# A change to a kernel

A Trainium2 kernel in raw Bass. Each change is traced through the code before it is run; then its result is given, and at the end why.

## The inputs

From the reference program:

~~~python
kernel_name = 'mk_conv_preact_d1_conv_nchw512_a931c7'
_drawn_inputs = setup_inputs
def setup_inputs(seed: int = 0):
    np.random.seed(seed)
    _w = jnp.asarray
    def _rec_inputs():
        import jax
        import jax.numpy as jnp
        _gk = jax.random.key(seed)
        x = -7.109e-05 + 0.9999 * jax.random.normal(jax.random.fold_in(_gk, 1), (8, 512, 128, 128), jnp.float32)
        return x
    x = _rec_inputs()
    def _L0_conv_setup():
        import jax, jax.numpy as jnp
        import numpy as np
        GROUPS = 32
        C = 512
        CG = C // GROUPS
        B, H, W = (8, 128, 128)
        EPS = 1e-05
        def _gn(x, w, b):
            m = jnp.mean(x, axis=(2, 3), keepdims=True)
            v = jnp.mean((x - m) ** 2, axis=(2, 3), keepdims=True)
            xn = (x - m) * jax.lax.rsqrt(v + EPS)
            return xn * w[None, :, None, None] + b[None, :, None, None]
        def _conv1x1(x, w, b):
            return jnp.einsum('nchw,oc->nohw', x, w) + b[None, :, None, None]
        key = jax.random.key(seed)
        ks = jax.random.split(key, 12)
        s = lambda k, shape: jax.random.normal(k, shape, dtype=jnp.float32) * 0.05
        return {'x': jax.random.normal(ks[0], (B, C, H, W), dtype=jnp.float32), 'w_cc': s(ks[1], (CG, 2 * CG)), 'b_cc': s(ks[2], (CG,)), 'gn1_w': jnp.ones((CG,), jnp.float32), 'gn1_b': jnp.zeros((CG,), jnp.float32), 'w_s1': s(ks[3], (CG, CG)), 'b_s1': s(ks[4], (CG,)), 'w_ph': s(ks[5], (CG, CG)), 'b_ph': s(ks[6], (CG,)), 'w_pw': s(ks[7], (CG, CG)), 'b_pw': s(ks[8], (CG,)), 'w_s3': s(ks[9], (CG, CG, 3, 3)), 'b_s3': s(ks[10], (CG,)), 'gn2_w': jnp.ones((CG,), jnp.float32), 'gn2_b': jnp.zeros((CG,), jnp.float32)}
    _L0_conv_all = _L0_conv_setup()
    _L0_conv_in = {k: v for k, v in _L0_conv_all.items() if k in ('w_cc', 'b_cc', 'gn1_w', 'gn1_b', 'w_s1', 'b_s1', 'w_ph', 'b_ph', 'w_pw', 'b_pw', 'w_s3', 'b_s3', 'gn2_w', 'gn2_b', )}
    del _L0_conv_all
    return {
        "x": x,
        "L0_conv_w_cc": _L0_conv_in["w_cc"],
        "L0_conv_b_cc": _L0_conv_in["b_cc"],
        "L0_conv_gn1_w": _L0_conv_in["gn1_w"],
        "L0_conv_gn1_b": _L0_conv_in["gn1_b"],
        "L0_conv_w_s1": _L0_conv_in["w_s1"],
        "L0_conv_b_s1": _L0_conv_in["b_s1"],
        "L0_conv_w_ph": _L0_conv_in["w_ph"],
        "L0_conv_b_ph": _L0_conv_in["b_ph"],
        "L0_conv_w_pw": _L0_conv_in["w_pw"],
        "L0_conv_b_pw": _L0_conv_in["b_pw"],
        "L0_conv_w_s3": _L0_conv_in["w_s3"],
        "L0_conv_b_s3": _L0_conv_in["b_s3"],
        "L0_conv_gn2_w": _L0_conv_in["gn2_w"],
        "L0_conv_gn2_b": _L0_conv_in["gn2_b"],
    }
def setup_inputs(seed=0):
    import zlib
    import numpy as np
    out = dict(_drawn_inputs(seed))
    spreads = {'L0_conv_gn1_w': (1.0, 0.2),
     'L0_conv_gn1_b': (0.0, 0.8),
     'L0_conv_gn2_w': (1.0, 0.6),
     'L0_conv_gn2_b': (0.0, 0.8)}
    factors = {'L0_conv_w_s1': 22.983,
     'L0_conv_b_s1': 8.0,
     'L0_conv_w_ph': 8.0,
     'L0_conv_b_ph': 8.0,
     'L0_conv_w_pw': 8.0,
     'L0_conv_b_pw': 8.0,
     'L0_conv_b_s3': 64.0}
    for name, (base, spread) in spreads.items():
        noise = np.random.default_rng([zlib.crc32(name.encode()), seed]).standard_normal(out[name].shape)
        drawn = base * np.exp(spread * noise) if base else spread * noise
        out[name] = jnp.asarray(drawn.astype(out[name].dtype))
    for name, factor in factors.items():
        out[name] = (out[name] * factor).astype(out[name].dtype)
    return out
~~~

## The kernel

This version passes the check below. Parts that the changes do not touch are left out, as marked.

~~~python
from contextlib import ExitStack
import concourse.bass as bass
from concourse import mybir
F32 = mybir.dt.float32
BF16 = mybir.dt.bfloat16
ALU = mybir.AluOpType
ACT = mybir.ActivationFunctionType
AX_X = mybir.AxisListType.X
P = 128
N, C, HT, W = 8, 512, 128, 128
CG = 16
RB = P // CG
NB = HT // RB
GROUPS = N * C // CG
PIX = HT * W
WP = W + 2
UNITS = GROUPS // 2
XS = 6
EPS = 1e-5
KW = 3
BB = 4
BANKS = NB // BB
PAIRS = RB // 2
QUAD = 2 * CG
ROW_TILE = P // 2
W_LOADS = 3
LATE = BANKS + 1 + 2 * RB
def conv_attention(nc, x, by_channel, same_channel, row_masks, out):
    x_g = x.rearrange("n (g c) (b r) w -> (n g) r c b w", c=CG, r=RB)
    out_g = out.rearrange("n (g c) (b r) w -> (n g) r c b w", c=CG, r=RB)
    with ExitStack() as ctx:
        def sb(name, shape, dt=F32):
            return ctx.enter_context(nc.sbuf_tensor(name, shape, dt))
        def psum(name, shape):
            return ctx.enter_context(nc.psum_tensor(name, shape, F32))
        def sem(name):
            return ctx.enter_context(nc.semaphore(name))
        xt = sb("xt", [P, XS, 2, NB, W])
        gated = sb("gated", [P, 2, 2, NB + 2, WP])
        sp_buf = sb("sp_buf", [P, 4, NB, W])
        junk = sb("junk", [P, 3, NB * W], BF16)
        weights = sb("weights", [P, by_channel.shape[1]])
        masks = sb("masks", [P, 3, RB])
        mask_pix = sb("mask_pix", [P, RB])
        W_conv = sb("W_conv", [P, KW, P])
        w_part = sb("w_part", [P, 2, KW, P])
        W_s1h = sb("W_s1h", [P, P])
        W_s1w = sb("W_s1w", [P, P])
        W_rows = sb("W_rows", [P, P])
        W_cols = sb("W_cols", [P, P])
        b_pos = sb("b_pos", [P, 2])
        W_ph = sb("W_ph", [P, P])
        W_pw = sb("W_pw", [P, P])
        W_gap = sb("W_gap", [P, P])
        W_gmp = sb("W_gmp", [P, P])
        W_gap_m = sb("W_gap_m", [P, P])
        W_ch_m = sb("W_ch_m", [P, P])
        M_all = sb("M_all", [P, P])
        M_chan = sb("M_chan", [P, P])
        S_chan = sb("S_chan", [P, P])
# ... lines 61 to 64 left out
        W_rows_m = sb("W_rows_m", [P, P])
        W_cols_m = sb("W_cols_m", [P, P])
        mx = sb("mx", [P, 2, 2])
        all_in = sb("all_in", [P, XS, 4])
# ... lines 69 to 80 left out
        consts = sb("consts", [P, 9])
# ... lines 82 to 87 left out
        conv_ps = psum("conv_ps", [P, BANKS, BB, W])
        norm_ps = psum("norm_ps", [P, 512])
        pos_ps = psum("pos_ps", [P, 512])
        gn2_ps = psum("gn2_ps", [P, 512])
        cw_ps = psum("cw_ps", [P, 512])
        w_in = sem("w_in")
        w_dve = sem("w_dve")
        w_pe = sem("w_pe")
        w_pool = sem("w_pool")
        x_in = [[sem(f"x_in{s}{j}") for j in range(2)] for s in range(XS)]
        stored = [sem(f"stored{s}") for s in range(4)]
        sums_done = sem("sums_done")
        tot_done = sem("tot_done")
        mx_done = sem("mx_done")
        mxx_done = sem("mxx_done")
        all_mm = sem("all_mm")
        negm_done = sem("negm_done")
        sq_done = sem("sq_done")
        var_done = sem("var_done")
# ... lines 107 to 130 left out
        final = sem("final")
# ... lines 132 to 137 left out
        kfac_done = sem("kfac_done")
        def row_partitions(r):
            at = QUAD * (r // 2) + r % 2
            return slice(at, QUAD * (r // 2 + 1), 2)
        ROW_ORDER = [r + half for r in range(RB // 2) for half in (0, RB // 2)]
        def later(n, first):
            return not isinstance(n, int) or n >= first
        def real(u):
            return not isinstance(u, int) or 0 <= u < UNITS
        def turns(eng, body):
            for t in range(1 - XS, UNITS + 1):
                body(t, t % XS, t // XS)
        def loads(k, q, d):
            return 16 * RB * (k + (q + d) // XS + 1)
# ... lines 152 to 154 left out
        wcc_rep, wconv_rep, ws1_rep, wph_rep, wpw_rep, vec = [
            weights[:, i:e] for i, e in zip(ends[:-1], ends[1:])]
        wcc_rep = wcc_rep.rearrange("p (s o) -> p s o", s=2)
        wconv_rep = wconv_rep.rearrange("p (kw kh o) -> p kw kh o", kw=KW, kh=3)
        V = {n: vec[:, i:i + 1] for i, n in enumerate(_VECS)}
        LATE_MEAN2 = slice(0, BANKS)
        LATE_VAR2 = slice(BANKS, BANKS + 1)
        MAXIMA = slice(BANKS + 1, LATE)
        EARLY_VAR2 = slice(2, 3)
        EARLY_MEAN2 = slice(3, 3 + BANKS)
        def after_late(t):
            return t + 4
        block = ctx.enter_context(nc.Block())
        @block.sync
        def _(sp):
            sp.dma_start(weights[:, :], by_channel).then_inc(w_in, 16)
            sp.dma_start(S_chan[:, :], same_channel).then_inc(w_in, 16)
            sp.dma_start(masks[:], row_masks).then_inc(w_in, 16)
            def body(t, q, k):
                def group(rows, n):
                    size = CG * PIX
                    at = n * size if isinstance(n, int) else sp.snap(n * size)
                    first = rows[0, 0]
                    return [bass.AP(tensor=first.tensor, offset=at + r * W, ap=[list(d) for d in first.ap])
                            for r in range(RB)]
                def load(v, vs, j):
                    if real(v):
                        come = group(x_g, 2 * v + j)
                        if later(v, XS):
                            sp.wait_ge(final, 2 * (v - XS) + j + 1)
                        for r in ROW_ORDER:
                            sp.dma_start(xt[row_partitions(r), vs, j], come[r]).then_inc(x_in[vs][j], 16)
                def store(u, s, j):
                    if real(u):
                        g = 2 * (s % 2) + j
                        to = group(out_g, 2 * u + j)
                        sp.wait_ge(final, 2 * u + j + 1)
                        for r in ROW_ORDER:
                            sp.dma_start(to[r], sp_buf[row_partitions(r), g]).then_inc(stored[g], 16)
                store(t - 1, (q - 1) % XS, 0)
                store(t - 1, (q - 1) % XS, 1)
                load(t + XS - 1, (q + XS - 1) % XS, 1)
            turns(sp, body)
            for g in range(4):
                sp.wait_ge(stored[g], 16 * RB * (GROUPS // 4))
        @block.gpsimd
        def _(pool):
            nc.gpsimd.memset(M_all[:, :], 1.0 / (CG * PIX)).then_inc(w_pool, 1)
            nc.gpsimd.memset(consts[:, 0:4], -0.5).then_inc(w_pool, 1)
            nc.gpsimd.memset(consts[:, 4:8], EPS).then_inc(w_pool, 1)
            nc.gpsimd.memset(consts[:, 8:9], 1.0).then_inc(w_pool, 1)
            nc.gpsimd.memset(var_e[:], 1.0).then_inc(w_pool, 1)
            nc.gpsimd.memset(all_in[:], 0.0).then_inc(w_pool, 1)
            nc.gpsimd.memset(late_in[:], 0.0).then_inc(w_pool, 1)
            pool.wait_ge(w_pool, 7)
            pool.wait_ge(w_in, 16 * W_LOADS)
            def rstd2_power(u, s, j):
                g = 2 * (s % 2) + j
                n = 2 * u + j
                pool.wait_ge(var2_done, n + 1)
                if later(n, 4):
                    pool.wait_ge(aff2, 2 * (n - 3))
                nc.gpsimd.tensor_tensor(rstd2[:, g:g + 1], var2_e[:, g:g + 1], consts[:, 0:1],
                                        ALU.pow).then_inc(rstd2_done, 1)
            def scaled_row_gate(u, s):
                pool.wait_ge(gates_done, 4 * u + 4)
                if later(u, 2):
                    pool.wait_ge(gp_done, 2 * (u - 1))
                nc.gpsimd.tensor_tensor(gate_hr[:, s % 2], gate_h[:, s % 2],
                                        rstd[:, s, 0:2].unsqueeze(2).to_broadcast([P, 2, NB]),
                                        ALU.mult).then_inc(ghr_done, 1)
            def gate_products(u, s, j):
                d = s % 2
                if j == 0:
                    pool.wait_ge(ghr_done, u + 1)
                if later(u, 2):
                    pool.wait_ge(conv_mm, 8 * (u - 2) + 4 * (j + 1))
                nc.gpsimd.tensor_tensor(gated[:, d, j, 1:1 + NB, 1:1 + W],
                                        gate_w[:, d, j].unsqueeze(1).to_broadcast([P, NB, W]),
                                        gate_hr[:, d, j].unsqueeze(2).to_broadcast([P, NB, W]),
                                        ALU.mult).then_inc(gp_done, 1)
            def fold_columns(u):
                pool.wait_ge(fold4_done, u + 1)
                if later(u, 1):
                    pool.wait_ge(pos_mm, u)
                nc.gpsimd.tensor_tensor(fold2[:], fold4[:, :, 0:2], fold4[:, :, 2:4], ALU.add).then_inc(fold2_done, 1)
            def channel_variance(u, s):
                pool.wait_ge(ch_in, 2 * u + 2)
                if later(u, 1):
                    pool.wait_ge(ch_norm, u)
                nc.gpsimd.tensor_tensor(ch[:, 1], ch[:, 0], ch[:, 0], ALU.subtract).then_inc(ch_var, 1)
                pool.wait_ge(ch_var, 3 * u + 1)
                nc.gpsimd.tensor_tensor(ch[:, 2], ch[:, 1], ch[:, 1], ALU.mult).then_inc(ch_var, 1)
                pool.wait_ge(ch_var, 3 * u + 2)
                if later(u, 1):
                    pool.wait_ge(rstd_done, u)
                nc.gpsimd.tensor_tensor(var_e[:, (s + 1) % 2, 2:4], ch[:, 2], consts[:, 4:6],
                                        ALU.add).then_inc(ch_var, 1)
            def channel_norm(u, s):
                pool.wait_ge(rstd_done, u + 2)
                if later(u, 1):
                    pool.wait_ge(cgate_done, u)
                nc.gpsimd.tensor_tensor(ch[:, 3], ch[:, 1], rstd[:, (s + 1) % XS, 2:4], ALU.mult).then_inc(ch_norm, 1)
            def rstd_power(u, s):
                if real(u):
                    pool.wait_ge(var_done, u + 1)
                if real(u - 1):
                    pool.wait_ge(ch_var, 3 * (u - 1) + 3)
                if later(u, XS):
                    pool.wait_ge(final, 2 * (u - XS) + 2)
                first = 0 if real(u) else 2
                nc.gpsimd.tensor_tensor(rstd[:, s, first:4], var_e[:, s % 2, first:4], consts[:, first:4],
                                        ALU.pow).then_inc(rstd_done, 1)
            def end_factor(u, s):
                pool.wait_ge(cgate_done, u + 1)
                if later(u, XS):
                    pool.wait_ge(final, 2 * (u - XS) + 2)
                nc.gpsimd.tensor_tensor(kfac[:, s], cgate[:, s % 2], rstd[:, s, 0:2], ALU.mult).then_inc(kfac_done, 1)
            def body(t, q, k):
                a, sa = t + 1, (q + 1) % XS
# ... lines 275 to 287 left out
                if real(b):
                    rstd2_power(b, sb_, 0)
                if real(a):
                    channel_variance(a, sa)
                if real(b):
                    rstd2_power(b, sb_, 1)
                if real(c) or real(a):
                    rstd_power(c, sc)
            turns(pool, body)
        @block.scalar
        def _(act):
            act.wait_ge(w_in, 16 * W_LOADS)
            act.wait_ge(w_pool, 7)
            def first_group(v):
                size = 2 * CG * PIX
                at = v * size if isinstance(v, int) else act.snap(v * size)
                first = x_g[0, 0]
                return [bass.AP(tensor=first.tensor, offset=at + r * W, ap=[list(d) for d in first.ap])
                        for r in range(RB)]
            def load(v, vs, come, rows):
                if real(v):
                    if rows[0] == 0 and later(v, XS):
                        act.wait_ge(final, 2 * (v - XS) + 1)
                    for r in rows:
                        act.dma_start(xt[row_partitions(r), vs, 0], come[r]).then_inc(x_in[vs][0], 16)
            def evacuate(u, s, n):
                j, k = n // BANKS, n % BANKS
                g = 2 * (s % 2) + j
                act.wait_ge(conv_mm, 8 * u + n + 1)
                if k == 0:
                    if later(u, 2):
                        act.wait_ge(stored[g], 8 * RB * (u - s % 2))
                sums2 = late_in[:, s % 2, k:k + 1] if j == 0 else early_in[:, s % 2, 1 + k:2 + k]
                nc.scalar.activation(sp_buf[:, g, k * BB:(k + 1) * BB], conv_ps[:, k], ACT.Identity,
                                     bias=V["b_s3"], accum_out=sums2).then_inc(evac, 1)
            def square2(u, s, j):
                g = 2 * (s % 2) + j
                n = 2 * u + j
                if j == 0:
                    act.wait_ge(late_mm, after_late(u))
                    sums2 = gn2_ps[:, LATE_MEAN2]
                else:
                    act.wait_ge(early_mm, u + 1)
                    sums2 = cw_ps[:, EARLY_MEAN2]
                if later(n, 4):
                    act.wait_ge(sig2, n - 3)
                nc.scalar.activation(share2[:, g], sums2, ACT.Copy, scale=-1.0,
                                     accum_out=negm2[:, g:g + 1]).then_inc(negm2_done, 1)
                act.wait_ge(negm2_done, n + 1)
                act.wait_ge(evac, BANKS * (n + 1))
                if later(n, 1):
                    act.wait_ge(sq2_done, n)
                squares = early_in[:, s % 2, 0:1] if j == 0 else late_in[:, (s + 1) % 2, BANKS:BANKS + 1]
                nc.scalar.activation(junk[:, 2], sp_buf[:, g].rearrange("p b w -> p (b w)"), ACT.Square,
                                     bias=negm2[:, g:g + 1], accum_out=squares).then_inc(sq2_done, 1)
            def variance2(u, s, j):
                g = 2 * (s % 2) + j
                n = 2 * u + j
                if j == 0:
                    act.wait_ge(early_mm, u + 1)
                    squares2 = cw_ps[:, EARLY_VAR2]
                else:
                    act.wait_ge(late_mm, after_late(u + 1))
                    squares2 = gn2_ps[:, LATE_VAR2]
                if later(n, 4):
                    act.wait_ge(rstd2_done, n - 3)
                nc.scalar.activation(var2_e[:, g:g + 1], squares2, ACT.Identity,
                                     bias=consts[:, 4:5]).then_inc(var2_done, 1)
            def spatial_gate(u, s, j):
                g = 2 * (s % 2) + j
                n = 2 * u + j
                act.wait_ge(rstd2_done, n + 1)
                if later(n, 4):
                    act.wait_ge(sig2, n - 3)
                nc.scalar.activation(scale2[:, g:g + 1], rstd2[:, g:g + 1], ACT.Copy,
                                     scale=V["gn2_w"]).then_inc(aff2, 1)
                act.wait_ge(aff2, 2 * n + 1)
                nc.scalar.activation(bias2[:, g:g + 1], negm2[:, g:g + 1], ACT.Identity,
                                     scale=scale2[:, g:g + 1], bias=V["gn2_b"]).then_inc(aff2, 1)
                act.wait_ge(aff2, 2 * n + 2)
                act.wait_ge(sq2_done, n + 1)
                flat = sp_buf[:, g].rearrange("p b w -> p (b w)")
                nc.scalar.activation(flat, flat, ACT.Sigmoid, scale=scale2[:, g:g + 1],
                                     bias=bias2[:, g:g + 1]).then_inc(sig2, 1)
            def gate_plus_one(u, s, j):
                flat = sp_buf[:, 2 * (s % 2) + j].rearrange("p b w -> p (b w)")
                act.wait_ge(sig2, 2 * u + j + 1)
                act.wait_ge(kfac_done, u + 1)
                nc.scalar.activation(flat, flat, ACT.Identity, scale=kfac[:, s, j:j + 1],
                                     bias=consts[:, 8:9]).then_inc(one_plus, 1)
            def square1(u, s, j, come):
                if j == 0:
                    act.wait_ge(negm_done, u + 1)
                act.wait_ge(x_in[s][j], come)
                if later(u, 1):
                    act.wait_ge(sq_done, 2 * u + j - 1)
                nc.scalar.activation(junk[:, j], xt[:, s, j].rearrange("p b w -> p (b w)"), ACT.Square,
                                     bias=negm[:, s, j:j + 1], accum_out=all_in[:, (s + 1) % XS, j:j + 1]).then_inc(sq_done, 1)
            def gates(u, s):
                d = s % 2
                pos = pos_ps[:, 0:2 * (NB + W)].rearrange("p (j n) -> p j n", j=2)
                act.wait_ge(pos_mm, u + 1)
                act.wait_ge(rstd_done, u + 1)
                for j in range(2):
                    nc.scalar.activation(gate_h[:, d, j], pos[:, j, 0:NB], ACT.Sigmoid,
                                         scale=rstd[:, s, j:j + 1], bias=b_pos[:, 0:1]).then_inc(gates_done, 1)
                if later(u, 2):
                    act.wait_ge(gp_done, 2 * (u - 1))
                for j in range(2):
                    nc.scalar.activation(gate_w[:, d, j], pos[:, j, NB:NB + W], ACT.Sigmoid,
                                         scale=rstd[:, s, j:j + 1], bias=b_pos[:, 1:2]).then_inc(gates_done, 1)
            def channel_in(u, s):
                act.wait_ge(ch_mm, u + 1)
                if later(u, 1):
                    act.wait_ge(ch_var, 3 * u)
                for j in range(2):
                    nc.scalar.activation(ch[:, 0, j:j + 1], cw_ps[:, j:j + 1], ACT.Identity,
                                         scale=rstd[:, s, j:j + 1], bias=V["b_cc"]).then_inc(ch_in, 1)
            def channel_gate(u, s):
                act.wait_ge(ch_norm, u + 1)
                if later(u, 2):
                    act.wait_ge(kfac_done, u - 1)
                nc.scalar.activation(cgate[:, s % 2], ch[:, 3], ACT.Sigmoid, scale=V["gn1_w"],
                                     bias=V["gn1_b"]).then_inc(cgate_done, 1)
            def body(t, q, k):
                a, sa = t + 1, (q + 1) % XS
                b, sb_ = t - 1, (q - 1) % XS
                c, sc = t + 2, (q + 2) % XS
                v, vs = t + XS - 2, (q + XS - 2) % XS
                come = first_group(v) if real(v) else None
                if real(b):
                    evacuate(b, sb_, 7)
                if real(a):
                    gates(a, sa)
                if real(t):
                    channel_gate(t, q)
                if real(c):
                    square1(c, sc, 0, loads(k, q, 2))
                load(v, vs, come, (0, 4))
                if real(t):
                    evacuate(t, q, 0)
                if real(c):
                    square1(c, sc, 1, loads(k, q, 2))
                load(v, vs, come, (1, 5))
                if real(t):
                    evacuate(t, q, 1)
                if real(b):
                    variance2(b, sb_, 0)
                    square2(b, sb_, 1)
                load(v, vs, come, (2, 6))
                if real(t):
                    evacuate(t, q, 2)
                if real(a):
                    channel_in(a, sa)
                if real(b):
                    spatial_gate(b, sb_, 0)
                load(v, vs, come, (3, 7))
                if real(t):
                    evacuate(t, q, 3)
                    evacuate(t, q, 4)
                if real(t):
                    evacuate(t, q, 5)
                if real(b):
                    variance2(b, sb_, 1)
                if real(t):
                    square2(t, q, 0)
                if real(b):
                    spatial_gate(b, sb_, 1)
                    gate_plus_one(b, sb_, 1)
                if real(t):
                    evacuate(t, q, 6)
            turns(act, body)
        @block.vector
        def _(dve):
            made = [0]
            def link(ins):
                made[0] += 1
                ins.then_inc(w_dve, 1)
                dve.wait_ge(w_dve, made[0])
            dve.wait_ge(w_in, 16 * W_LOADS)
            def expand(dst, rep, mask):
                by_row = mask.rearrange("p (q t) -> p q t", t=2)
                for pair in range(PAIRS):
                    link(nc.vector.tensor_tensor(
                        dst[:, QUAD * pair:QUAD * (pair + 1)].rearrange("p (o t) -> p o t", t=2),
                        rep.unsqueeze(2).to_broadcast([P, CG, 2]),
                        by_row[:, pair].unsqueeze(1).to_broadcast([P, CG, 2]), ALU.mult))
            for kw in range(KW):
                expand(W_conv[:, kw], wconv_rep[:, kw, 1], masks[:, 1])
                for i, kh in enumerate((0, 2)):
                    expand(w_part[:, i, kw], wconv_rep[:, kw, kh], masks[:, kh])
                    link(nc.vector.tensor_tensor(W_conv[:, kw], W_conv[:, kw], w_part[:, i, kw], ALU.add))
            expand(W_s1h[:, :], ws1_rep[:, :], masks[:, 1])
            expand(W_ph[:, :], wph_rep[:, :], masks[:, 1])
            expand(W_pw[:, :], wpw_rep[:, :], masks[:, 1])
            expand(W_gmp[:, :], wcc_rep[:, 1], masks[:, 1])
            for dst, rep in ((W_s1w, ws1_rep[:, :]), (W_gap, wcc_rep[:, 0])):
                for pair in range(PAIRS):
                    link(nc.vector.tensor_scalar(
                        dst[:, QUAD * pair:QUAD * (pair + 1)].rearrange("p (o t) -> p o t", t=2),
                        rep.unsqueeze(2).to_broadcast([P, CG, 2]), 1.0 / RB, None, ALU.mult))
            link(nc.vector.tensor_tensor(W_ch_m[:, :], W_gap[:, :], W_gmp[:, :], ALU.add))
            link(nc.vector.tensor_scalar(W_gap_m[:, :], W_gap[:, :], 1.0 / (NB * W), None, ALU.mult))
            link(nc.vector.tensor_scalar(M_chan[:, :], S_chan[:, :], 1.0 / PIX, None, ALU.mult))
            link(nc.vector.tensor_scalar(mask_pix[:, :], masks[:, 1], float(PIX), None, ALU.mult))
            dve.wait_ge(w_pe, 1)
            link(nc.vector.tensor_copy(W_rows_m[:, :], pos_ps[:, 0:P]))
            link(nc.vector.tensor_copy(W_cols_m[:, :], pos_ps[:, P:2 * P]))
            link(nc.vector.tensor_scalar(W_rows[:, :], pos_ps[:, 0:P], 1.0 / W, None, ALU.mult))
            link(nc.vector.tensor_scalar(W_cols[:, :], pos_ps[:, P:2 * P], 1.0 / NB, None, ALU.mult))
            link(nc.vector.tensor_tensor(W_gap_m[:, :], W_gap_m[:, :], norm_ps[:, 0:P], ALU.subtract))
            link(nc.vector.tensor_tensor(b_pos[:, :], pos_ps[:, 2 * P:2 * P + 2], vec[:, 4:6], ALU.add))
            link(nc.vector.memset(gated[:].rearrange("p s j b w -> p (s j b w)"), 0.0))
            def gate_x(u, s, j):
                g = 2 * (s % 2) + j
                n = 2 * u + j
                flat = sp_buf[:, g].rearrange("p b w -> p (b w)")
                dve.wait_ge(sig2, n + 1)
                if j == 1:
                    dve.wait_ge(one_plus, u + 1)
                nc.vector.scalar_tensor_tensor(flat, xt[:, s, j].rearrange("p b w -> p (b w)"), negm[:, s, j:j + 1],
                                               flat, ALU.add, ALU.mult).then_inc(fin_a, 1)
            def add_x(u, s, j):
                g = 2 * (s % 2) + j
                n = 2 * u + j
                flat = sp_buf[:, g].rearrange("p b w -> p (b w)")
                dve.wait_ge(fin_a, n + 1)
                dve.wait_ge(kfac_done, u + 1)
                nc.vector.scalar_tensor_tensor(flat, flat, kfac[:, s, j:j + 1],
                                               xt[:, s, j].rearrange("p b w -> p (b w)"),
                                               ALU.mult, ALU.add).then_inc(final, 1)
            def add_mean(u, s, j):
                g = 2 * (s % 2) + j
                flat = sp_buf[:, g].rearrange("p b w -> p (b w)")
                dve.wait_ge(fin_a, 2 * u + j + 1)
                nc.vector.tensor_scalar(flat, flat, negm[:, s, j:j + 1], None, ALU.subtract).then_inc(final, 1)
            def fold_columns(u, s):
                if later(u, 1):
                    dve.wait_ge(fold4_done, u)
                nc.vector.tensor_tensor(fold8[:], xt[:, s, :, 0:8], xt[:, s, :, 8:16], ALU.add).then_inc(fold8_done, 1)
                dve.wait_ge(fold8_done, u + 1)
                if later(u, 1):
                    dve.wait_ge(fold2_done, u)
                nc.vector.tensor_tensor(fold4[:], fold8[:, :, 0:4], fold8[:, :, 4:8], ALU.add).then_inc(fold4_done, 1)
            def row_sums(u, s, come):
                for j in range(2):
                    dve.wait_ge(x_in[s][j], come)
                if later(u, 2):
                    dve.wait_ge(pos_mm, u - 1)
                nc.vector.tensor_reduce(sums[:, s % 2].rearrange("p j b -> p (j b)"),
                                        xt[:, s].rearrange("p j b w -> p (j b) w"), AX_X,
                                        ALU.add).then_inc(sums_done, 1)
            def totals(u, s):
                dve.wait_ge(sums_done, u + 1)
                if later(u, XS):
                    dve.wait_ge(ch_mm, u - XS + 1)
                nc.vector.tensor_reduce(all_in[:, s, 2:4], sums[:, s % 2], AX_X, ALU.add).then_inc(tot_done, 1)
            def maxima(u, s):
                if later(u, 1):
                    dve.wait_ge(mxx_done, u)
                nc.vector.tensor_reduce(mx[:, s % 2], xt[:, s].rearrange("p j b w -> p j (b w)"), AX_X,
                                        ALU.max).then_inc(mx_done, 1)
                dve.wait_ge(mx_done, u + 1)
                if later(u, 2):
                    dve.wait_ge(late_mm, after_late(u - 5))
                nc.vector.tensor_tensor(late_in[:, (s + 1) % 2, MAXIMA].rearrange("p (j r) -> p j r", j=2),
                                        mx[:, s % 2].unsqueeze(2).to_broadcast([P, 2, RB]),
                                        mask_pix[:, :].unsqueeze(1).to_broadcast([P, 2, RB]),
                                        ALU.mult).then_inc(mxx_done, 1)
            def channel_maxima(u, s):
                dve.wait_ge(late_mm, after_late(u - 3))
                if real(u - 4):
                    dve.wait_ge(var2_done, 2 * (u - 4) + 2)
                if real(u - 3):
                    dve.wait_ge(negm2_done, 2 * (u - 3) + 1)
                if later(u, 2):
                    dve.wait_ge(ch_mm, u - 1)
                nc.vector.tensor_reduce(gmx[:, s % 2], gn2_ps[:, MAXIMA].rearrange("p (j r) -> p j r", j=2),
                                        AX_X, ALU.max).then_inc(gmx_done, 1)
            def variance1(u, s):
                dve.wait_ge(all_mm, u + 2)
                if later(u, 2):
                    dve.wait_ge(rstd_done, u - 1)
                nc.vector.tensor_scalar(var_e[:, s % 2, 0:2], norm_ps[:, 0:2], EPS, None, ALU.add).then_inc(var_done, 1)
            def mean1(u, s):
                dve.wait_ge(all_mm, u + 1)
                if later(u, XS):
                    dve.wait_ge(final, 2 * (u - XS) + 2)
                nc.vector.tensor_scalar(negm[:, s], norm_ps[:, 2:4], -1.0, None, ALU.mult).then_inc(negm_done, 1)
            def modulate(u, s, j):
                dve.wait_ge(gp_done, 2 * u + j + 1)
                inner = gated[:, s % 2, j, 1:1 + NB, 1:1 + W]
                nc.vector.scalar_tensor_tensor(inner, xt[:, s, j], negm[:, s, j:j + 1], inner,
                                               ALU.add, ALU.mult).then_inc(mod_done, 1)
            def body(t, q, k):
                a, sa = t + 1, (q + 1) % XS
                b, sb_ = t - 1, (q - 1) % XS
                c, sc = t + 2, (q + 2) % XS
                e, se = t + 3, (q + 3) % XS
                if real(e):
                    row_sums(e, se, loads(k, q, 3))
                    totals(e, se)
                if real(c):
                    channel_maxima(c, sc)
                if real(e):
                    maxima(e, se)
                if real(a):
                    modulate(a, sa, 0)
                    modulate(a, sa, 1)
                if real(b):
                    gate_x(b, sb_, 0)
                    add_x(b, sb_, 0)
                if real(c):
                    variance1(c, sc)
                if real(e):
                    mean1(e, se)
                    fold_columns(e, se)
                if real(b):
                    gate_x(b, sb_, 1)
                    add_mean(b, sb_, 1)
            turns(dve, body)
        @block.tensor
        def _(pe):
            pe.wait_ge(w_dve, 70)
            pe.wait_ge(w_pool, 7)
            nc.tensor.matmul(norm_ps[:, 0:P], M_all[:, :], W_ch_m[:, :], start=True, stop=True)
            nc.tensor.matmul(pos_ps[:, 0:P], W_s1h[:, :], W_ph[:, :], start=True, stop=True)
            nc.tensor.matmul(pos_ps[:, P:2 * P], W_s1w[:, :], W_pw[:, :], start=True, stop=True)
            nc.tensor.matmul(pos_ps[:, 2 * P:2 * P + 1], W_ph[:, :], V["b_s1"], start=True, stop=True)
            nc.tensor.matmul(pos_ps[:, 2 * P + 1:2 * P + 2], W_pw[:, :], V["b_s1"], start=True,
                             stop=True).then_inc(w_pe, 1)
            pe.wait_ge(w_dve, 77)
            pos = pos_ps[:, 0:2 * (NB + W)].rearrange("p (j n) -> p j n", j=2)
            def mm(ps, lhsT, rhs, start=True, stop=True):
                return nc.tensor.matmul(ps, lhsT, rhs, start=start, stop=stop)
            def body(t, q, k):
                a, sa = t + 1, (q + 1) % XS
                b, sb_ = t - 1, (q - 1) % XS
                c, sc = t + 2, (q + 2) % XS
                dc = sc % 2
                e, se = t + 3, (q + 3) % XS
                def all_channels():
                    if real(c) or real(e):
                        if real(e):
                            pe.wait_ge(tot_done, e + 1)
                        if real(c):
                            pe.wait_ge(sq_done, 2 * c + 2)
                            pe.wait_ge(negm_done, c + 1)
                            if later(c, 1):
                                pe.wait_ge(var_done, c)
                        mm(norm_ps[:, 0:4], M_all[:, :], all_in[:, se]).then_inc(all_mm, 1)
                def late():
                    if real(t):
# ... lines 641 to 650 left out
                    if real(t) or real(b) or real(e):
                        mm(gn2_ps[:, 0:LATE], M_chan[:, :], late_in[:, q % 2]).then_inc(late_mm, 1)
                def early():
                    if real(b):
                        pe.wait_ge(sq2_done, 2 * b + 1)
                        pe.wait_ge(evac, 8 * b + 8)
                        if later(b, 1):
                            pe.wait_ge(var2_done, 2 * b - 1)
                            pe.wait_ge(negm2_done, 2 * b)
                        mm(cw_ps[:, 2:3 + BANKS], M_chan[:, :], early_in[:, sb_ % 2]).then_inc(early_mm, 1)
                def positions():
                    if real(c):
# ... lines 663 to 674 left out
                def channel():
                    if real(a):
                        pe.wait_ge(gmx_done, a + 1)
                        pe.wait_ge(tot_done, a + 1)
                        if later(a, 1):
                            pe.wait_ge(ch_in, 2 * (a - 1) + 2)
                        if real(b - 1):
                            pe.wait_ge(negm2_done, 2 * b)
                        mm(cw_ps[:, 0:2], W_gap_m[:, :], all_in[:, sa, 2:4], stop=False)
                        mm(cw_ps[:, 0:2], W_gmp[:, :], gmx[:, sa % 2], start=False).then_inc(ch_mm, 1)
                def tiles(u, d, n, half, kw, start):
                    j, k = n // BANKS, n % BANKS
                    for o in range(PAIRS):
                        band = 1 + BB * k
                        if half == 1 and o == 0:
                            band -= 1
                        if half == 0 and o == PAIRS - 1:
                            band += 1
                        rows = slice(ROW_TILE * half, ROW_TILE * (half + 1))
                        cols = slice(QUAD * o, QUAD * (o + 1))
                        ins = mm(conv_ps[cols, k], W_conv[rows, kw, cols],
                                 gated[rows, d, j, band:band + BB, kw:kw + W], start=start and kw == 0,
                                 stop=not start and kw == KW - 1)
                    return ins
                def slot(n, first=0, last=KW):
                    if real(t) and first == 0:
                        if n % BANKS == 0:
                            pe.wait_ge(mod_done, 2 * t + n // BANKS + 1)
                        if later(8 * t + n, BANKS):
                            pe.wait_ge(evac, 8 * t + n - BANKS + 1)
                        pe.sem_inc(bank_free, 1)
                    for kw in range(first, last):
                        if real(t):
                            ins = tiles(t, q % 2, n, 0, kw, True)
                            if kw == KW - 1:
                                ins.then_inc(upper_mm, 1)
                        if real(t) if n > 0 else real(b):
                            if kw == 0:
                                pe.wait_ge(upper_mm, 8 * t + n)
                                pe.sem_inc(upper_ready, 1)
                            if n > 0:
                                ins = tiles(t, q % 2, n - 1, 1, kw, False)
                            else:
                                ins = tiles(b, sb_ % 2, 7, 1, kw, False)
                            if kw == KW - 1:
                                ins.then_inc(conv_mm, 1)
# ... lines 721 to 732 left out
_VECS = ["b_cc", "gn1_w", "gn1_b", "b_s1", "b_ph", "b_pw", "b_s3", "gn2_w", "gn2_b"]
def kernel(**inputs):
# ... lines 735 to 737 left out
    def get(name):
        return np.asarray(inputs["L0_conv_" + name])
# ... lines 740 to 755 left out
    t = {n[3:]: nc.dram_tensor(n, a.shape, mybir.dt.from_np(a.dtype), kind="ExternalInput").ap()
         for n, a in arrays.items()}
    out = nc.dram_tensor("out_0", (N, C, HT, W), F32, kind="ExternalOutput").ap()
# ... lines 759 to 762 left out
~~~

## The check

Each version is built for the chip and then run in the instruction-level simulator with its race detector on. The run must end, and the outputs must be finite and agree with the reference within bounds. A version can fail by a data race, a semaphore race, a deadlock, NaN or inf, wrong values, a read of memory that it has not written, or a refusal by the build. The simulator fills memory that was never written with NaN and refuses most reads of bytes that still belong to an earlier tile.

## Change 1, to the kernel above

~~~diff
--- before.py
+++ after.py
@@ -25,6 +25,10 @@
 ROW_TILE = P // 2
 W_LOADS = 3
 LATE = BANKS + 1 + 2 * RB
+POOL_SETUP = 11
+CONV_SETUP = KW * 3 * PAIRS + 2
+DVE_FIRST = 6 * PAIRS + 4
+DVE_SETUP = DVE_FIRST + 6
 def conv_attention(nc, x, by_channel, same_channel, row_masks, out):
     x_g = x.rearrange("n (g c) (b r) w -> (n g) r c b w", c=CG, r=RB)
     out_g = out.rearrange("n (g c) (b r) w -> (n g) r c b w", c=CG, r=RB)
@@ -39,6 +43,7 @@
         gated = sb("gated", [P, 2, 2, NB + 2, WP])
         sp_buf = sb("sp_buf", [P, 4, NB, W])
         junk = sb("junk", [P, 3, NB * W], BF16)
+        warm = sb("warm", [P, 1])
         weights = sb("weights", [P, by_channel.shape[1]])
         masks = sb("masks", [P, 3, RB])
         mask_pix = sb("mask_pix", [P, RB])
@@ -94,6 +99,7 @@
         w_dve = sem("w_dve")
         w_pe = sem("w_pe")
         w_pool = sem("w_pool")
+        w_conv = sem("w_conv")
         x_in = [[sem(f"x_in{s}{j}") for j in range(2)] for s in range(XS)]
         stored = [sem(f"stored{s}") for s in range(4)]
         sums_done = sem("sums_done")
@@ -189,7 +195,7 @@
                         g = 2 * (s % 2) + j
                         to = group(out_g, 2 * u + j)
                         sp.wait_ge(final, 2 * u + j + 1)
-                        for r in ROW_ORDER:
+                        for r in ROW_ORDER[:RB // 2] if u == UNITS - 1 else ROW_ORDER:
                             sp.dma_start(to[r], sp_buf[row_partitions(r), g]).then_inc(stored[g], 16)
                 store(t - 1, (q - 1) % XS, 0)
                 store(t - 1, (q - 1) % XS, 1)
@@ -206,8 +212,30 @@
             nc.gpsimd.memset(var_e[:], 1.0).then_inc(w_pool, 1)
             nc.gpsimd.memset(all_in[:], 0.0).then_inc(w_pool, 1)
             nc.gpsimd.memset(late_in[:], 0.0).then_inc(w_pool, 1)
-            pool.wait_ge(w_pool, 7)
+            for s in range(2):
+                nc.gpsimd.memset(gated[:, s, :, 0:NB + 2:NB + 1, :], 0.0).then_inc(w_pool, 1)
+                nc.gpsimd.memset(gated[:, s, :, 1:1 + NB, 0:WP:WP - 1], 0.0).then_inc(w_pool, 1)
+            pool.wait_ge(w_pool, POOL_SETUP)
             pool.wait_ge(w_in, 16 * W_LOADS)
+            def expand_conv(dst, rep, mask, made):
+                by_row = mask.rearrange("p (q t) -> p q t", t=2)
+                for pair in range(PAIRS):
+                    nc.gpsimd.tensor_tensor(
+                        dst[:, QUAD * pair:QUAD * (pair + 1)].rearrange("p (o t) -> p o t", t=2),
+                        rep.unsqueeze(2).to_broadcast([P, CG, 2]),
+                        by_row[:, pair].unsqueeze(1).to_broadcast([P, CG, 2]), ALU.mult).then_inc(w_conv, 1)
+                return made + PAIRS
+            pool.wait_ge(w_dve, DVE_FIRST)
+            made = 0
+            for kw in range(KW):
+                made = expand_conv(W_conv[:, kw], wconv_rep[:, kw, 1], masks[:, 1], made)
+                for i, kh in enumerate((0, 2)):
+                    made = expand_conv(w_part[:, i, kw], wconv_rep[:, kw, kh], masks[:, kh], made)
+            for i in range(2):
+                pool.wait_ge(w_conv, made)
+                nc.gpsimd.tensor_tensor(W_conv[:], W_conv[:], w_part[:, i], ALU.add).then_inc(w_conv, 1)
+                made += 1
+            assert made == CONV_SETUP
             def rstd2_power(u, s, j):
                 g = 2 * (s % 2) + j
                 n = 2 * u + j
@@ -296,8 +324,6 @@
             turns(pool, body)
         @block.scalar
         def _(act):
-            act.wait_ge(w_in, 16 * W_LOADS)
-            act.wait_ge(w_pool, 7)
             def first_group(v):
                 size = 2 * CG * PIX
                 at = v * size if isinstance(v, int) else act.snap(v * size)
@@ -310,6 +336,17 @@
                         act.wait_ge(final, 2 * (v - XS) + 1)
                     for r in rows:
                         act.dma_start(xt[row_partitions(r), vs, 0], come[r]).then_inc(x_in[vs][0], 16)
+            def last_stores():
+                u = UNITS - 1
+                s = u % XS
+                for j in range(2):
+                    g = 2 * (s % 2) + j
+                    at = (2 * u + j) * CG * PIX
+                    first = out_g[0, 0]
+                    act.wait_ge(final, 2 * u + j + 1)
+                    for r in ROW_ORDER[RB // 2:]:
+                        to = bass.AP(tensor=first.tensor, offset=at + r * W, ap=[list(d) for d in first.ap])
+                        act.dma_start(to, sp_buf[row_partitions(r), g]).then_inc(stored[g], 16)
             def evacuate(u, s, n):
                 j, k = n // BANKS, n % BANKS
                 g = 2 * (s % 2) + j
@@ -415,10 +452,14 @@
                 c, sc = t + 2, (q + 2) % XS
                 v, vs = t + XS - 2, (q + XS - 2) % XS
                 come = first_group(v) if real(v) else None
+                if t == -2:
+                    act.wait_ge(w_in, 16 * W_LOADS)
+                    act.wait_ge(w_pool, POOL_SETUP)
+                    nc.scalar.activation(warm[:, :], consts[:, 8:9], ACT.Sigmoid)
+                if real(a):
+                    gates(a, sa)
                 if real(b):
                     evacuate(b, sb_, 7)
-                if real(a):
-                    gates(a, sa)
                 if real(t):
                     channel_gate(t, q)
                 if real(c):
@@ -439,6 +480,8 @@
                     evacuate(t, q, 2)
                 if real(a):
                     channel_in(a, sa)
+                if t == UNITS:
+                    variance2(b, sb_, 1)
                 if real(b):
                     spatial_gate(b, sb_, 0)
                 load(v, vs, come, (3, 7))
@@ -447,7 +490,7 @@
                     evacuate(t, q, 4)
                 if real(t):
                     evacuate(t, q, 5)
-                if real(b):
+                if real(b) and t < UNITS:
                     variance2(b, sb_, 1)
                 if real(t):
                     square2(t, q, 0)
@@ -457,13 +500,13 @@
                 if real(t):
                     evacuate(t, q, 6)
             turns(act, body)
+            last_stores()
         @block.vector
         def _(dve):
             made = [0]
             def link(ins):
                 made[0] += 1
                 ins.then_inc(w_dve, 1)
-                dve.wait_ge(w_dve, made[0])
             dve.wait_ge(w_in, 16 * W_LOADS)
             def expand(dst, rep, mask):
                 by_row = mask.rearrange("p (q t) -> p q t", t=2)
@@ -472,11 +515,6 @@
                         dst[:, QUAD * pair:QUAD * (pair + 1)].rearrange("p (o t) -> p o t", t=2),
                         rep.unsqueeze(2).to_broadcast([P, CG, 2]),
                         by_row[:, pair].unsqueeze(1).to_broadcast([P, CG, 2]), ALU.mult))
-            for kw in range(KW):
-                expand(W_conv[:, kw], wconv_rep[:, kw, 1], masks[:, 1])
-                for i, kh in enumerate((0, 2)):
-                    expand(w_part[:, i, kw], wconv_rep[:, kw, kh], masks[:, kh])
-                    link(nc.vector.tensor_tensor(W_conv[:, kw], W_conv[:, kw], w_part[:, i, kw], ALU.add))
             expand(W_s1h[:, :], ws1_rep[:, :], masks[:, 1])
             expand(W_ph[:, :], wph_rep[:, :], masks[:, 1])
             expand(W_pw[:, :], wpw_rep[:, :], masks[:, 1])
@@ -486,18 +524,22 @@
                     link(nc.vector.tensor_scalar(
                         dst[:, QUAD * pair:QUAD * (pair + 1)].rearrange("p (o t) -> p o t", t=2),
                         rep.unsqueeze(2).to_broadcast([P, CG, 2]), 1.0 / RB, None, ALU.mult))
+            link(nc.vector.tensor_scalar(M_chan[:, :], S_chan[:, :], 1.0 / PIX, None, ALU.mult))
+            link(nc.vector.tensor_scalar(mask_pix[:, :], masks[:, 1], float(PIX), None, ALU.mult))
+            dve.wait_ge(w_dve, made[0])
             link(nc.vector.tensor_tensor(W_ch_m[:, :], W_gap[:, :], W_gmp[:, :], ALU.add))
             link(nc.vector.tensor_scalar(W_gap_m[:, :], W_gap[:, :], 1.0 / (NB * W), None, ALU.mult))
-            link(nc.vector.tensor_scalar(M_chan[:, :], S_chan[:, :], 1.0 / PIX, None, ALU.mult))
-            link(nc.vector.tensor_scalar(mask_pix[:, :], masks[:, 1], float(PIX), None, ALU.mult))
-            dve.wait_ge(w_pe, 1)
-            link(nc.vector.tensor_copy(W_rows_m[:, :], pos_ps[:, 0:P]))
-            link(nc.vector.tensor_copy(W_cols_m[:, :], pos_ps[:, P:2 * P]))
-            link(nc.vector.tensor_scalar(W_rows[:, :], pos_ps[:, 0:P], 1.0 / W, None, ALU.mult))
-            link(nc.vector.tensor_scalar(W_cols[:, :], pos_ps[:, P:2 * P], 1.0 / NB, None, ALU.mult))
-            link(nc.vector.tensor_tensor(W_gap_m[:, :], W_gap_m[:, :], norm_ps[:, 0:P], ALU.subtract))
-            link(nc.vector.tensor_tensor(b_pos[:, :], pos_ps[:, 2 * P:2 * P + 2], vec[:, 4:6], ALU.add))
-            link(nc.vector.memset(gated[:].rearrange("p s j b w -> p (s j b w)"), 0.0))
+            assert made[0] == DVE_FIRST
+            def products_taken():
+                dve.wait_ge(w_pe, 1)
+                dve.wait_ge(w_dve, DVE_FIRST)
+                link(nc.vector.tensor_copy(W_rows_m[:, :], pos_ps[:, 0:P]))
+                link(nc.vector.tensor_copy(W_cols_m[:, :], pos_ps[:, P:2 * P]))
+                link(nc.vector.tensor_scalar(W_rows[:, :], pos_ps[:, 0:P], 1.0 / W, None, ALU.mult))
+                link(nc.vector.tensor_scalar(W_cols[:, :], pos_ps[:, P:2 * P], 1.0 / NB, None, ALU.mult))
+                link(nc.vector.tensor_tensor(W_gap_m[:, :], W_gap_m[:, :], norm_ps[:, 0:P], ALU.subtract))
+                link(nc.vector.tensor_tensor(b_pos[:, :], pos_ps[:, 2 * P:2 * P + 2], vec[:, 4:6], ALU.add))
+                assert made[0] == DVE_SETUP
             def gate_x(u, s, j):
                 g = 2 * (s % 2) + j
                 n = 2 * u + j
@@ -587,6 +629,8 @@
                 if real(e):
                     row_sums(e, se, loads(k, q, 3))
                     totals(e, se)
+                if t == -3:
+                    products_taken()
                 if real(c):
                     channel_maxima(c, sc)
                 if real(e):
@@ -608,15 +652,15 @@
             turns(dve, body)
         @block.tensor
         def _(pe):
-            pe.wait_ge(w_dve, 70)
-            pe.wait_ge(w_pool, 7)
+            pe.wait_ge(w_dve, DVE_FIRST)
+            pe.wait_ge(w_pool, POOL_SETUP)
             nc.tensor.matmul(norm_ps[:, 0:P], M_all[:, :], W_ch_m[:, :], start=True, stop=True)
             nc.tensor.matmul(pos_ps[:, 0:P], W_s1h[:, :], W_ph[:, :], start=True, stop=True)
             nc.tensor.matmul(pos_ps[:, P:2 * P], W_s1w[:, :], W_pw[:, :], start=True, stop=True)
             nc.tensor.matmul(pos_ps[:, 2 * P:2 * P + 1], W_ph[:, :], V["b_s1"], start=True, stop=True)
             nc.tensor.matmul(pos_ps[:, 2 * P + 1:2 * P + 2], W_pw[:, :], V["b_s1"], start=True,
                              stop=True).then_inc(w_pe, 1)
-            pe.wait_ge(w_dve, 77)
+            pe.wait_ge(w_dve, DVE_SETUP)
             pos = pos_ps[:, 0:2 * (NB + W)].rearrange("p (j n) -> p j n", j=2)
             def mm(ps, lhsT, rhs, start=True, stop=True):
                 return nc.tensor.matmul(ps, lhsT, rhs, start=start, stop=stop)
@@ -697,6 +741,8 @@
                                  stop=not start and kw == KW - 1)
                     return ins
                 def slot(n, first=0, last=KW):
+                    if t == 0 and n == 0:
+                        pe.wait_ge(w_conv, CONV_SETUP)
                     if real(t) and first == 0:
                         if n % BANKS == 0:
                             pe.wait_ge(mod_done, 2 * t + n // BANKS + 1)
~~~

### Trace

1. Hunks in order.
 - Constants: POOL_SETUP 11, CONV_SETUP, DVE_FIRST, DVE_SETUP.
 - New SBUF tensor `warm`; new semaphore `w_conv`.
 - SP: the last unit's stores are cut to `ROW_ORDER[:RB // 2]`.
 - Pool: four border memsets of `gated`, the `W_conv` expansion and two adds.
 - ACT: start waits move to `t == -2`, a warm-up Sigmoid is added, `last_stores` is added, `gates` goes before `evacuate(b, sb_, 7)`, and `variance2(b, sb_, 1)` is earlier at `t == UNITS`.
 - DVE: `link` loses its wait, the `W_conv` expansion and `gated` memset go, and the PSUM-reading setup moves to `products_taken()` at `t == -3`.
 - PE: new counts, and a `w_conv` wait in `slot`.

2. Counts. PAIRS is 4. DVE setup makes 4 expands x 4 = 16, then 2 x 4 = 8, then `M_chan` and `mask_pix` for 26, then `W_ch_m` and `W_gap_m` for 28. DVE_FIRST = 6*4+4 = 28. `products_taken` adds 6, giving 34 = DVE_SETUP. Pool makes 7 + 2*2 = 11. The convolution setup makes 3*3*4 = 36 plus 2 = 38, and CONV_SETUP = 36+2. All asserts hold.

3. SP and ACT stores. UNITS = 128, so the last u is 127, s = 127 % 6 = 1 and g = 2, 3. SP sends rows 0,4,1,5; ACT sends 2,6,3,7. The ACT offset `(2 * u + j) * CG * PIX + r * W` equals that of `group`. Each g still receives 64 * 8 * 16 increments, which is the closing wait of 16*8*64. Could the mixed increments meet an earlier wait? The evacuation wait for u = 127 is 8*8*126 = 8064, met by 63 earlier stores; the new ones come only after `final`, which depends on that evacuation. That wait has one set of increments that can satisfy it.

4. Borders of `gated`. `0:NB + 2:NB + 1` is 0:18:17, rows 0 and 17. `0:WP:WP - 1` is 0:130:129, columns 0 and 129. The interior is written whole by `gate_products` before `modulate` reads it behind `gp_done`. The PE reads borders behind `pe.wait_ge(w_pool, POOL_SETUP)`. Every byte has a writer, and partition steps stay in dim 0.

5. Pool `W_conv`. Operands are SBUF, behind `w_in`. The kh=1 and two w_part expansions go to disjoint columns. `pool.wait_ge(w_conv, made)` with 36, then 37, orders each add after its producers. The sum order per element is unchanged. The PE waits for 38 in `slot` at t=0, n=0; before that neither `real(t)` nor `real(b)` holds, so no tile reads it. The calls of `slot` are partly left out. Pool's wait on `w_dve` 28 needs only DVE work behind `w_in`, so no cycle forms.

6. DVE without link waits. The first 26 instructions write disjoint places and read only DMA inputs. `dve.wait_ge(w_dve, made[0])` at 26 precedes the readers of `W_gap` and `W_gmp`. The in-place `W_gap_m` subtraction is behind `dve.wait_ge(w_dve, DVE_FIRST)`. The PE overwrites `pos_ps` and `norm_ps` only after 34.

7. ACT start. At t = -5 to -3 the body has only loads, because c = t+2 is negative. The first compute is at t = -2, behind both waits. `warm` has one writer and no reader. The loads of v = 0 at t = -4 now start without `w_pool`. That removes an edge: `x_in` completion no longer implies that Pool's memsets finished. Who relied on it?

8. ACT reorder. `gates(a)` needs `pos_mm` and `rstd_done` for t+1, both produced by turn t-1 work; the PE slots of that turn need evacuations up to bank n=4 of unit t-1, already issued. No dependence on `evacuate(b, sb_, 7)` appears, though `positions` is partly left out. `variance2` at t = 128 needs `late_mm` 132, the late matmul of turn 128, whose squares come from `square2(b, sb_, 1)` earlier in that turn. The unseen part of `late` is not guessed at.

9. DVE at t = -3, by hand. e = 0. `row_sums(0, 0, 128)` waits for `x_in[0][0]` and `x_in[0][1]` at 128. `totals(0, 0)` waits `sums_done` 1; `later(0, XS)` is false. It writes `all_in[:, 0, 2:4]`. Only afterwards does `products_taken()` run with `dve.wait_ge(w_pe, 1)`.

10. Who else writes those bytes? Pool: `nc.gpsimd.memset(all_in[:], 0.0).then_inc(w_pool, 1)`. Formerly the DVE had passed `w_pe` 1 before any turn, and the PE raises that only after `w_pool`, so the memset came first. Now the DVE's waits before `totals` are `w_in` (SP DMAs), `w_dve` (itself), `x_in` (ACT and SP DMAs, none behind `w_pool`) and `sums_done` (itself). SP's first loads for v = 0 have no `final` wait. No chain from Pool reaches the DVE.

11. Does a printed line close it another way? Pool does not wait for `sums_done` or `tot_done` before the memset either. The engines run separate streams and synchronize only through semaphores, per the Trainium skill's Architecture page. So the zero fill and the totals of unit 0 overlap in `all_in[:, 0, 2:4]` with no order. In time the memset probably ends far earlier, since eight loads per group and a reduction precede the totals, so values would likely be right; the missing edge remains for a detector.

12. Neighbours of that fault. `maxima(0)` writes `late_in`, also memset by Pool, but it follows `products_taken`, whose `w_pe` wait covers it. ACT's accumulations into `all_in` follow `POOL_SETUP`. `variance1` on `var_e` follows `w_pe` too. Only `totals` of unit 0 slipped ahead.

13. Weighing. Counts, stores, borders and `W_conv` hold. The unordered pair is Pool's memset of `all_in` against the DVE's first `totals`, met in the first real DVE turn and independent of the data. The forecast is a data race reported there, with some doubt only over whether the detector judges by order or by actual overlap.

Verdict before the run: it fails with a data race (chance of passing: 15 in 100).

### Result

The version failed with a data race.

~~~text
RaceCondition: Single-core race (core 0)
WRITE(all_in) without proper synchronization with prior op WRITE(all_in) which is Pool instruction #10, but this WRITE is only synchronized with Pool instructions through #4.
Prior Instruction I-3508 :  PL Memset out=[dt.float32@all_in_set:[[24, 128], [1, 24]]] mode=Const constant=0  update:S[w_pool]++1
Current Instruction I-19170 : DVE TensorReduce wait:S[sums_done]>=1 out=[dt.float32@all_in_set+2:[[24, 128], [1, 2]]] in=[dt.float32@sums_set:[[64, 128], [16, 2], [1, 16]]] op=AluOpType.add axis=AxisListType.X  update:S[tot_done]++1
~~~

## Trying a fix

Steps 10 and 11 found this fault. Pool instruction #10, I-3508, is the `all_in` memset; I-19170 is the DVE reduction of `totals(0, 0)`, behind only `sums_done` >= 1. The DVE needs its own wait for `w_pool` at `POOL_SETUP` before that first write; elsewhere `w_pe` covers it.

~~~diff
--- before.py
+++ after.py
@@ -629,4 +629,6 @@
                 if real(e):
                     row_sums(e, se, loads(k, q, 3))
+                    if t == -3:
+                        dve.wait_ge(w_pool, POOL_SETUP)
                     totals(e, se)
                 if t == -3:
~~~

The wait stands between `row_sums` and `totals` of unit 0, so the zero fill ends before the reduction writes. `w_pool` gets exactly 11 increments, all from Pool memsets that wait for nothing, so no cycle forms and no count changes. The first race may have hidden another fault: the moved `gates` and `variance2`, or the `w_conv` wait in `slot`, whose surroundings are partly left out. The printed orders hold, so passing is likely. Chance of passing: 84 in 100.

The patched version passed the check.

The run confirms that the added wait ends the race and that nothing behind it fails; the patched version was not run on a chip. "behind only `sums_done` >= 1" is too narrow: waits for `w_in`, `w_dve` and `x_in` precede it too. The patch cures the fault. It gives up overlap of `totals(0, 0)` with the five later memsets. "The DVE needs its own wait" is too strict: calling `products_taken()` before `totals(0, 0)` would also put that write behind `w_pool`, through `w_pe`.

## Why change 1 failed

The deciding rule comes from the Trainium skill's Architecture page: engines synchronize only through semaphores. In the kernel before the change, the DVE setup passed `dve.wait_ge(w_pe, 1)` before any turn, and the PE raises `w_pe` only after its `w_pool` wait. ACT's own `w_pool` wait also stood before its loads.

On a chip a late memset would zero unit 0's sums and spoil its means. The loads and a row reduction come first, so the memset likely finishes earlier, but that is not run.

The trace in hindsight. The trace's forecast was right. Steps 9 to 11 decided it, and they hold.

Step 8 is false in one number: "need evacuations up to bank n=4 of unit t-1". The wait is `8 * t + n - BANKS + 1`. For unit t-1 and n = 7 it is 8(t-1) + 4, met by evacuations n = 0 to 3, so the last one is n=3. The conclusion survives.

Steps 5 and 8 lean partly on left-out lines (`slot` calls, `late`, `positions`). The patched version keeps those parts and passes, which settles them for the check. The doubt in step 13, order or actual overlap, is settled by the message: it reports missing synchronization.

To carry over. When a setup wait moves later or is removed on an engine, list every buffer another engine initialises, and check that each access to it, a read as well as a write, still follows that initialisation through a semaphore chain. Chains that run through a third engine count too.
